# A change to a kernel

A Trainium2 kernel in raw Bass for eight cores. Each change is traced through the code before it is run; then its result is given, and at the end why.

## The inputs

From the reference program:

~~~python
kernel_name = 'mk_conv_seq_d1_conv_nhwc512_d753d5'
_drawn_inputs = setup_inputs
def setup_inputs(seed: int = 0):
    np.random.seed(seed)
    _w = jnp.asarray
    def _rec_inputs():
        import jax
        import jax.numpy as jnp
        _gk = jax.random.key(seed)
        x = -9.26e-05 + 0.9999 * jax.random.normal(jax.random.fold_in(_gk, 1), (8, 96, 96, 512), jnp.float32)
        return x
    x = _rec_inputs()
    def _L0_conv_setup():
        import jax, jax.numpy as jnp
        import numpy as np
        NEG_INF = -1e+30
        def _cc_attention(q, k, v):
            B, H, W, _ = q.shape
            sv = jnp.einsum('bhwc,bgwc->bhwg', q, k)
            eye = jnp.eye(H, dtype=bool)[:, None, :]
            sv = jnp.where(eye, NEG_INF, sv)
            sh = jnp.einsum('bhwc,bhuc->bhwu', q, k)
            a = jax.nn.softmax(jnp.concatenate([sv, sh], axis=-1), axis=-1)
            av, ah = (a[..., :H], a[..., H:H + W])
            yv = jnp.einsum('bhwg,bgwc->bhwc', av, v)
            yh = jnp.einsum('bhwu,bhuc->bhwc', ah, v)
            return yv + yh
        key = jax.random.key(seed)
        ks = jax.random.split(key, 7)
        B, H, W, C = (8, 96, 96, 512)
        c = C // 8
        s = lambda n: 1.0 / np.sqrt(n)
        return {'x': jax.random.normal(ks[0], (B, H, W, C), jnp.float32), 'Wq': jax.random.normal(ks[1], (C, c), jnp.float32) * s(C), 'bq': jnp.zeros((c,), jnp.float32), 'Wk': jax.random.normal(ks[2], (C, c), jnp.float32) * s(C), 'bk': jnp.zeros((c,), jnp.float32), 'Wv': jax.random.normal(ks[3], (C, C), jnp.float32) * s(C), 'bv': jnp.zeros((C,), jnp.float32), 'gamma': jnp.float32(0.5)}
    _L0_conv_all = _L0_conv_setup()
    _L0_conv_in = {k: v for k, v in _L0_conv_all.items() if k in ('Wq', 'bq', 'Wk', 'bk', 'Wv', 'bv', 'gamma', )}
    del _L0_conv_all
    return {
        "x": x,
        "L0_conv_Wq": _L0_conv_in["Wq"],
        "L0_conv_bq": _L0_conv_in["bq"],
        "L0_conv_Wk": _L0_conv_in["Wk"],
        "L0_conv_bk": _L0_conv_in["bk"],
        "L0_conv_Wv": _L0_conv_in["Wv"],
        "L0_conv_bv": _L0_conv_in["bv"],
        "L0_conv_gamma": _L0_conv_in["gamma"],
    }
def setup_inputs(seed=0):
    import zlib
    import numpy as np
    out = dict(_drawn_inputs(seed))
    spreads = {'L0_conv_bq': (0.0, 0.1), 'L0_conv_bk': (0.0, 0.1), 'L0_conv_bv': (0.0, 0.1)}
    factors = {}
    for name, (base, spread) in spreads.items():
        noise = np.random.default_rng([zlib.crc32(name.encode()), seed]).standard_normal(out[name].shape)
        drawn = base * np.exp(spread * noise) if base else spread * noise
        out[name] = jnp.asarray(drawn.astype(out[name].dtype))
    for name, factor in factors.items():
        out[name] = (out[name] * factor).astype(out[name].dtype)
    return out
~~~

## The kernel

This version passes the check below. Parts that the changes do not touch are left out, as marked.

~~~python
import concourse.bass as bass
from concourse import mybir
from contextlib import ExitStack
FP32 = mybir.dt.float32
FP32R = mybir.dt.float32r
BF16 = mybir.dt.bfloat16
ALU = mybir.AluOpType
ACT = mybir.ActivationFunctionType
AX = mybir.AxisListType
NEG_INF = -1e30
P = 128
R = 4
S = 3
CHUNK = 2
DMA_SCRATCH = 1024
LOW_BASE, SBUF_BASE, SBUF_END = DMA_SCRATCH + 128, 16512, 229344
def pipeline(count, steps):
    leads = [lead for lead, _ in steps]
    for t in range(-max(leads), count - min(leads)):
        for lead, step in steps:
            if 0 <= t + lead < count:
                step(t + lead)
def within(step, first, end):
    return lambda i: step(i) if first <= i < end else None
class Place:
    def __init__(self, nc, offset, end):
        self.nc, self.offset, self.end = nc, offset, end
    def tensor(self, name, shape, dtype=FP32):
        size = 4
        for n in shape[1:]:
            size *= n
        t = self.nc.alloc_sbuf_tensor_at(name, shape, dtype, offset=self.offset)
        self.offset += (size + 31) // 32 * 32
        assert self.offset <= self.end, (name, self.offset, self.end)
        return t
def criss_cross_attention(nc, x, xt, w_kq_in, b_kq, w_v_in, b_v, gamma, out):
    H, W, C = x.shape
    GR, _, KC, TOK = xt.shape
    D = w_kq_in.shape[2] // 2
    assert H == W and 2 * D == P and C == KC * P and TOK == R * W and GR * R == H
    L = W
    GC = W // S
    chunks = [range(1)] + [range(i, min(i + CHUNK, GC)) for i in range(1, GC, CHUNK)]
    CH = len(chunks)
    chunk_of = {i: j for j, steps in enumerate(chunks) for i in steps}
    SC = S * CHUNK
    XC = 8
    XR = 2 * R
    XA, HL, QR, PC = 6, 4, 4, 3
    PADS = 6 + XC
    FIRST = 2
    BIAS = GR // 3
    LATE = GR - 3
    EARLY = GC - 6
    FIRST_W_V = GC - KC
    assert FIRST <= XA
    e_scratch = nc.dram_tensor("row_exps", (GR, W, R * L), FP32, kind="Internal").ap()
    kq_at = SBUF_BASE + 4 * KC * H * W
    free_at = kq_at + 4 * H * W
    mixed = Place(nc, SBUF_BASE, kq_at).tensor("mixed", [P, GR, KC, TOK])
    kq = Place(nc, kq_at, free_at).tensor("kq", [P, H * W])
    keep = Place(nc, free_at, SBUF_END)
    ident = keep.tensor("ident", [P, P])
    factor = keep.tensor("factor", [H, W])
    factor_t = keep.tensor("factor_t", [W, H])
    bias_kq = keep.tensor("bias_kq", [P, 1])
    bias_out = keep.tensor("bias_out", [P, KC])
    gam = keep.tensor("gam", [P, 1])
    a = Place(nc, SBUF_BASE, kq_at)
    xa = [a.tensor(f"xa{i}", [P, KC, TOK]) for i in range(XA)]
    xa_hi = [a.tensor(f"xa_hi{i}", [P, KC, TOK], FP32R) for i in range(HL)]
# ... lines 72 to 77 left out
    low = Place(nc, LOW_BASE, SBUF_BASE)
    xc_low = [low.tensor(f"xc{i}", [P, C]) for i in range(2 * S, XC)]
    w_v_raw = low.tensor("w_v_raw", [P, KC, C])
    k_cols = [low.tensor(f"k_cols{i}", [P, S, H]) for i in range(2)]
    b = Place(nc, keep.offset, SBUF_END)
    xc = [b.tensor(f"xc{i}", [P, C]) for i in range(S)]
    q_cols = [b.tensor(f"q_cols{i}", [P, S, H]) for i in range(2)]
# ... lines 85 to 91 left out
    nmax_row = b.tensor("nmax_row", [W, H])
    sum_row = b.tensor("sum_row", [W, H])
    nmax_row_t = b.tensor("nmax_row_t", [H, W])
    sum_row_t = b.tensor("sum_row_t", [H, W])
    c = Place(nc, kq_at, free_at)
    xr = [c.tensor(f"xr{i}", [W, C]) for i in range(R)]
    w_v = [c.tensor(f"w_v_{part}", [P, KC, C], FP32R) for part in ("hi", "lo")]
    e_in = [c.tensor(f"e_in{i}", [W, R, L]) for i in range(2)]
    pt_rows = [c.tensor(f"pt_rows{i}", [L, TOK]) for i in range(2)]
    mix_hi = [c.tensor("mix_hi0", [P, KC, TOK], FP32R)]
    c = Place(nc, keep.offset, SBUF_END)
    xr += [c.tensor(f"xr{i}", [W, C]) for i in range(R, XR)]
    assert XR - R == S + 1 and 4 * C <= 2 * 4 * S * H
    c.offset = keep.offset + S * 4 * C + 2 * 4 * S * H
    mix_hi.append(c.tensor("mix_hi1", [P, KC, TOK], FP32R))
    xo = [c.tensor(f"xo{i}", [P, KC, TOK]) for i in range(2)]
    mix_lo = [nc.alloc_sbuf_tensor_at(f"mix_lo{g}", [P, KC, TOK], FP32R, offset=SBUF_BASE + 4 * g * KC * TOK)
              for g in range(GR)]
    ctx = ExitStack()
    bank = [ctx.enter_context(nc.psum_tensor(f"bank{i}", [P, 512], FP32)) for i in range(8)]
    A_KQ, A_S, IDLE_A = (0, 1, 4), (2, 3, 7), 5
    B_Z, B_PT, B_S, B_NMAX, B_SUM, B_F = (0, 1, 2), 3, (4, 5), 6, 7, 7
    C_Z, C_PT, C_Y = (6, 0, 1, 7), 3, (4, 5, 2)
    def sem(name):
        return ctx.enter_context(nc.semaphore(name))
    def sems(name, n):
        return [sem(f"{name}{i}") for i in range(n)]
    w_kq_loaded = sem("w_kq_loaded")
    w_kq_hi_made = sem("w_kq_hi_made")
    w_kq_lo_made = sem("w_kq_lo_made")
    bias_kq_loaded = sem("bias_kq_loaded")
# ... lines 123 to 126 left out
    wv_hi_made = sem("wv_hi_made")
    wv_lo_made = sem("wv_lo_made")
    idle_made = sem("idle_made")
    zeroed = sem("zeroed")
    consts_made = sem("consts_made")
    padded = sem("padded")
# ... lines 133 to 143 left out
    row_exps_made = sem("row_exps_made")
    row_exps_kept = sem("row_exps_kept")
    nmax_turned = sem("nmax_turned")
    nmax_t_made = sem("nmax_t_made")
    sum_turned = sem("sum_turned")
    sum_t_made = sem("sum_t_made")
    xc_loaded = sems("xc_loaded", XC)
    q_cols_made = sem("q_cols_made")
    k_cols_made = sem("k_cols_made")
    col_scores_made = sem("col_scores_made")
    col_scores_masked = sem("col_scores_masked")
# ... lines 155 to 167 left out
    col_kept = sems("col_kept", S)
    factor_turned = sem("factor_turned")
    factor_t_made = sem("factor_t_made")
# ... lines 171 to 176 left out
    row_added = sem("row_added")
    mix_hi_made = sem("mix_hi_made")
    mix_lo_made = sem("mix_lo_made")
    projected = sem("projected")
# ... lines 181 to 183 left out
    HI_CUT, LO_CUT = 896, 1024
    HI_ACT, HI_DVE, LO_DVE, LO_POOL = slice(0, HI_CUT), slice(HI_CUT, KC * TOK), slice(0, LO_CUT), slice(LO_CUT, KC * TOK)
    def flat(tile):
        return tile[:, :, :].rearrange("c k t -> c (k t)")
    def pieces(g, share):
        return [slice(k * TOK, (k + 1) * TOK) for k in range(KC)] if g < FIRST else [share]
    def split_count(g, k, from_first):
        return KC * g + k + 1 if g < FIRST else (KC * FIRST if from_first else 0) + g - FIRST + 1
    def wait_xa(eng, g, k):
        if g < FIRST:
            eng.wait_ge(xa_first_loaded[KC * g + k], 16)
        else:
            eng.wait_ge(xa_loaded[g % XA], (g // XA + (g % XA >= FIRST)) * 16)
    def wait_hi(eng, g, k):
        if g < FIRST or k * TOK < HI_CUT:
            eng.wait_ge(hi_act_made, split_count(g, k, True))
        if g >= FIRST and (k + 1) * TOK > HI_CUT:
            eng.wait_ge(hi_dve_made, split_count(g, k, False))
    def wait_lo(eng, g, k):
        if g < FIRST or k * TOK < LO_CUT:
            eng.wait_ge(lo_dve_made, split_count(g, k, True))
        if g >= FIRST and (k + 1) * TOK > LO_CUT:
            eng.wait_ge(lo_pool_made, split_count(g, k, False))
    def chunk_cols(j):
        return slice(chunks[j].start * S, chunks[j].stop * S)
    def in_chunk(i, s):
        return (i - chunks[chunk_of[i]].start) * S + s
    def chunk_size(j):
        return len(chunks[j]) * S
    def mixed_col(i, s):
        return mixed[:, :, :, :].rearrange("c g k (r w) -> c w k g r", w=W)[:, i * S + s, :, :, :]
    def mixed_bank(s):
        return bank[B_Z[s]][:, 0:KC * H].rearrange("c (k g r) -> c k g r", k=KC, r=R)
    block = ctx.enter_context(nc.Block())
    @block.sync
    def _(sp):
        sp.dma_start(w_kq_raw[:, :, :], w_kq_in).then_inc(w_kq_loaded, 16)
        for k in range(KC):
            sp.dma_start(xa[0][:, k, :], xt[0][:, k, :]).then_inc(xa_first_loaded[k], 16)
        sp.dma_start(bias_kq[:, :], b_kq).then_inc(bias_kq_loaded, 16)
        def load_xa(g):
            if g >= XA:
                for k in range(KC):
                    wait_lo(sp, g - XA, k)
            if 0 < g < FIRST:
                for k in range(KC):
                    sp.dma_start(xa[g][:, k, :], xt[g][:, k, :]).then_inc(xa_first_loaded[KC * g + k], 16)
            if g >= FIRST:
                sp.dma_start(xa[g % XA][:, :, :], xt[g]).then_inc(xa_loaded[g % XA], 16)
            if g == BIAS:
                sp.dma_start(gam[:, :], gamma.rearrange("(o n) -> o n", o=1).to_broadcast([P, 1])).then_inc(gam_loaded, 16)
                sp.dma_start(bias_out[:, :], b_v).then_inc(bias_out_loaded, 16)
        def wait_col_mixed(n):
            sp.wait_ge(col_mixed[n % S], n // S + 1)
        def load_xc(i, s):
            n = i * S + s
            if n >= XC:
                wait_col_mixed(n - XC)
            sp.dma_start(xc[n % XC][0:H, :], x[:, n, :]).then_inc(xc_loaded[n % XC], 16)
        def keep_exps(g):
            sp.wait_ge(row_exps_made, g + 1)
            sp.dma_start(e_scratch[g], e_rows[g][:, :, :].rearrange("w r l -> w (r l)")).then_inc(row_exps_kept, 16)
        def load_w_v(k):
            sp.dma_start(w_v_raw[:, k, :], w_v_in[:, k, :]).then_inc(w_v_loaded[k], 16)
# ... lines 248 to 256 left out
        def load_row(g, r):
            n = g * R + r
            if g >= 2:
                sp.wait_ge(row_mixed[r], g - 1)
            elif g == 1 and r < S:
                wait_col_mixed(W - XC + (r - W) % XC)
            sp.dma_start(xr[n % XR][:, :], x[n]).then_inc(xr_loaded[n % XR], 16)
        def load_exps(g):
            if g == 0:
                sp.wait_ge(row_exps_kept, GR * 16)
            if g >= 2:
                sp.wait_ge(p_rows_turned, g - 1)
            sp.dma_start(e_in[g % 2][:, :, :].rearrange("w r l -> w (r l)"), e_scratch[g]).then_inc(
                e_in_loaded[g % 2], 16)
        early = ([lambda: load_exps(0)] + [lambda r=r: load_row(0, r) for r in range(R)]
                 + [lambda: load_exps(1), lambda: load_row(1, S)])
        for i in range(2, GC):
            for s in range(S):
                load_xc(i, s)
            if i == EARLY:
                sp.wait_ge(col_scores_made, GC)
            if i >= EARLY:
                early[i - EARLY]()
        early[GC - EARLY]()
        def load_xo(g):
            if g == 0:
                sp.wait_ge(col_mixed[S - 1], GC)
                sp.wait_ge(factor_made, CH)
            if g >= 2:
                sp.wait_ge(stored[g % 2], (g // 2) * 16)
            sp.dma_start(xo[g % 2][:, :, :], xt[g]).then_inc(xo_loaded[g % 2], 16)
        def store_out(g):
            if g < GR - 1:
                sp.wait_ge(out_made, KC * (g + 1))
                sp.dma_start(out[g], xo[g % 2][:, :, :]).then_inc(stored[g % 2], 16)
            else:
                for k in range(KC):
                    sp.wait_ge(out_made, KC * g + k + 1)
                    sp.dma_start(out[g][:, k, :], xo[g % 2][:, k, :]).then_inc(stored[g % 2], 16)
        for r in range(S):
            load_row(1, r)
        def load_xr(g):
            if g >= 2:
                for r in range(R):
                    load_row(g, r)
# ... lines 302 to 305 left out
    def _(pool):
        nc.gpsimd.memset(idle[:, :], 0.0).then_inc(idle_made, 1)
        def split_low(g):
            wait_hi(pool, g, KC - 1)
            if g >= HL:
                pool.wait_ge(kq_made, g - HL + 1)
            nc.gpsimd.tensor_tensor(flat(xa_lo[g % HL])[:, LO_POOL], flat(xa[g % XA])[:, LO_POOL],
                                    flat(xa_hi[g % HL])[:, LO_POOL].bitcast(FP32), ALU.subtract).then_inc(lo_pool_made, 1)
        def make_constants():
            nc.gpsimd.memset(ident[:, :], 0.0)
            nc.gpsimd.memset(diag[:, :], 0.0).then_inc(zeroed, 1)
            pool.wait_ge(zeroed, 1)
            nc.gpsimd.affine_select(out=ident[:, :], in_=ident[:, :], compare_op=ALU.not_equal, fill=1.0, base=0,
                                    pattern=[[-1, P]], channel_multiplier=1)
            nc.gpsimd.affine_select(out=diag[:, :], in_=diag[:, :], compare_op=ALU.not_equal, fill=NEG_INF, base=0,
                                    pattern=[[-1, L]], channel_multiplier=1).then_inc(consts_made, 1)
        make_constants()
        pool.wait_ge(consts_made, 1)
        for i in range(2):
            nc.gpsimd.memset(q_cols[i][D:P, :, :], 0.0).then_inc(padded, 1)
            nc.gpsimd.memset(k_cols[i][D:P, :, :], 0.0).then_inc(padded, 1)
        pool.wait_ge(padded, 4)
        for i in range(2):
            nc.gpsimd.memset(pt_cols[i][L:P, :], 0.0).then_inc(padded, 1)
        for i in range(XC):
            nc.gpsimd.memset(xc[i][H:P, :], 0.0).then_inc(padded, 1)
        pool.wait_ge(padded, PADS)
        for g in range(FIRST, GR):
            split_low(g)
        pool.wait_ge(kq_kept, GR)
        for i in range(GC):
            if i >= 2:
                pool.wait_ge(col_scores_made, i - 1)
            nc.gpsimd.tensor_copy(q_cols[i % 2][0:D, :, :], kq[D:P, :].rearrange("d (h w) -> d w h", w=W)[
                :, i * S:(i + 1) * S, :]).then_inc(q_cols_made, 1)
            nc.gpsimd.tensor_copy(k_cols[i % 2][0:D, :, :], kq[0:D, :].rearrange("d (h w) -> d w h", w=W)[
                :, i * S:(i + 1) * S, :]).then_inc(k_cols_made, 1)
        def normalise_rows(g):
            pool.wait_ge(e_in_loaded[g % 2], (g // 2 + 1) * 16)
            if g == 0:
                pool.wait_ge(factor_t_made, 1)
            nc.gpsimd.tensor_tensor(e_in[g % 2][:, :, :], e_in[g % 2][:, :, :],
                                    factor_t[:, g * R:(g + 1) * R].unsqueeze(2).to_broadcast([W, R, L]),
                                    ALU.mult).then_inc(p_rows_made, 1)
        for g in range(GR):
            normalise_rows(g)
    @block.tensor
    def _(pe):
        def turn(dst, src, n):
            return nc.tensor.transpose(dst, src, ident[0:n, 0:n])
        def stay_warm(products, at):
            for _ in range(products):
                nc.tensor.matmul(bank[at][:, :], idle[:, 0:P], idle[:, :], start=True, stop=True)
        def project_kq(g):
            if g >= len(A_KQ):
                pe.wait_ge(kq_kept, g - len(A_KQ) + 1)
                pe.wait_ge(q_rows_made, g - len(A_KQ) + 1)
            kq_bank = bank[A_KQ[g % len(A_KQ)]][:, 0:TOK]
            if g < FIRST:
# ... lines 365 to 372 left out
            else:
# ... lines 374 to 381 left out
                for k in range(KC):
                    wait_lo(pe, g, k)
                    last = nc.tensor.matmul(kq_bank, w_kq[0][:, k, :], xa_lo[g % HL][:, k, :], start=False, stop=k == KC - 1)
            last.then_inc(kq_made, 1)
        def score_rows(g):
            pe.wait_ge(kq_kept, g + 1)
            pe.wait_ge(q_rows_made, g + 1)
            if g >= len(A_S):
                pe.wait_ge(row_exps_made, g - len(A_S) + 1)
            for r in range(R):
                last = nc.tensor.matmul(bank[A_S[g % len(A_S)]][0:W, r * L:(r + 1) * L], q_rows[g % QR][:, r * W:(r + 1) * W],
                                        kq[0:D, g * TOK + r * W:g * TOK + (r + 1) * W], start=True, stop=True)
            last.then_inc(row_scores_made, 1)
        pe.wait_ge(idle_made, 1)
        stay_warm(9, IDLE_A)
        pe.wait_ge(w_kq_hi_made, 1)
        pipeline(GR, [(0, project_kq), (-1, within(score_rows, 0, 1)), (-2, within(score_rows, 1, LATE)),
                      (-1, within(score_rows, LATE, GR))])
        def score_cols(i):
            if i == 0:
                pe.wait_ge(padded, PADS)
            pe.wait_ge(q_cols_made, i + 1)
            pe.wait_ge(k_cols_made, i + 1)
            if i >= 2:
                pe.wait_ge(col_scores_masked, i - 1)
            for s in range(S):
                last = nc.tensor.matmul(bank[B_S[i % 2]][0:H, s * L:(s + 1) * L], q_cols[i % 2][:, s, :],
                                        k_cols[i % 2][:, s, :], start=True, stop=True)
            last.then_inc(col_scores_made, 1)
        def turn_stats(i):
            if i == 0:
                pe.wait_ge(consts_made, 1)
                pe.wait_ge(row_max_made, GR)
                turn(bank[B_NMAX][0:H, 0:W], nmax_row[:, :], W).then_inc(nmax_turned, 1)
            if i == 2:
                pe.wait_ge(row_exps_made, GR)
                turn(bank[B_SUM][0:H, 0:W], sum_row[:, :], W).then_inc(sum_turned, 1)
        def turn_p_cols(i):
            pe.wait_ge(p_cols_made, chunk_of[i] + 1)
            if i >= 1:
                pe.wait_ge(pt_cols_made, i)
            for s in range(S):
                last = turn(bank[B_PT][0:L, s * H:(s + 1) * H], p_cols[chunk_of[i] % PC][:, in_chunk(i, s), :], H)
            last.then_inc(p_cols_turned, 1)
        def mix_cols(i):
            pe.wait_ge(pt_cols_made, i + 1)
            for s in range(S):
                n = i * S + s
                pe.wait_ge(xc_loaded[n % XC], (n // XC + 1) * 16)
                if i >= 1:
                    pe.wait_ge(col_kept[s], i)
                for k in range(KC):
                    last = nc.tensor.matmul(bank[B_Z[s]][:, k * H:(k + 1) * H], xc[n % XC][:, k * P:(k + 1) * P],
                                            pt_cols[i % 2][:, s * H:(s + 1) * H], start=True, stop=True)
                last.then_inc(col_mixed[s], 1)
        def turn_factor(i):
            if i == GC - 2:
                pe.wait_ge(factor_made, CH)
                pe.wait_ge(sum_t_made, 1)
                turn(bank[B_F][0:W, 0:H], factor[:, :], H).then_inc(factor_turned, 1)
        def turn_p_rows(g):
            pe.wait_ge(p_rows_made, g + 1)
            if g == 0:
                pe.wait_ge(pt_cols_made, GC)
            else:
                pe.wait_ge(pt_rows_made, g)
            for r in range(R):
                last = turn(bank[C_PT][0:L, r * W:(r + 1) * W], e_in[g % 2][:, r, :], W)
            last.then_inc(p_rows_turned, 1)
        def turn_first_rows(i):
            if i == GC - 1:
                turn_p_rows(0)
        BRIDGE_SCORES, BRIDGE_TURN = (0, 2, 2, 1, 2, 1), 3
        def bridge_scores(i):
            if i < len(BRIDGE_SCORES):
                stay_warm(BRIDGE_SCORES[i], B_Z[0])
        def bridge_turn(i):
            if i == 0:
                stay_warm(BRIDGE_TURN, B_Z[0])
        pipeline(GC, [(1, within(turn_p_cols, 2, GC)), (1, turn_factor), (0, turn_first_rows),
                      (0, mix_cols), (1, within(turn_p_cols, 1, 2)), (7, bridge_scores), (6, within(score_cols, 6, 7)),
                      (7, within(score_cols, 0, 6)), (7, within(score_cols, 7, GC)), (7, turn_stats), (3, bridge_turn),
                      (3, within(turn_p_cols, 0, 1))])
        def mix_rows(g):
            pe.wait_ge(pt_rows_made, g + 1)
            for r in range(R):
                if g == 0:
                    pe.wait_ge(*((nmax_t_made, 1), (col_kept[0], GC), (col_kept[1], GC), (factor_t_made, 1))[r])
                else:
                    pe.wait_ge(row_added, (g - 1) * R + r + 1)
                n = g * R + r
                pe.wait_ge(xr_loaded[n % XR], (n // XR + 1) * 16)
                for k in range(KC):
                    last = nc.tensor.matmul(bank[C_Z[r]][:, k * W:(k + 1) * W], xr[n % XR][:, k * P:(k + 1) * P],
                                            pt_rows[g % 2][:, r * W:(r + 1) * W], start=True, stop=True)
                last.then_inc(row_mixed[r], 1)
        def project_v(g):
            pe.wait_ge(mix_hi_made, g + 1)
            if g == 0:
                pe.wait_ge(wv_hi_made, KC)
                pe.wait_ge(wv_lo_made, KC)
            for m in range(KC):
                n = g * KC + m
                if n < len(C_Y):
                    pe.wait_ge(*((col_scores_masked, GC), (col_scores_masked, GC), (col_kept[2], GC))[n])
                else:
                    pe.wait_ge(out_made, n - len(C_Y) + 1)
                y = bank[C_Y[n % len(C_Y)]][:, 0:TOK]
                cols = slice(m * P, (m + 1) * P)
                for k in range(KC):
                    nc.tensor.matmul(y, w_v[0][:, k, cols], mix_hi[g % 2][:, k, :], start=k == 0, stop=False)
                    nc.tensor.matmul(y, w_v[1][:, k, cols], mix_hi[g % 2][:, k, :], start=False, stop=False)
                if m == 0:
                    pe.wait_ge(mix_lo_made, g + 1)
                for k in range(KC):
                    last = nc.tensor.matmul(y, w_v[0][:, k, cols], mix_lo[g][:, k, :], start=False, stop=k == KC - 1)
                last.then_inc(projected, 1)
        pipeline(GR, [(2, within(turn_p_rows, 1, 2)), (1, mix_rows), (2, within(turn_p_rows, 2, GR)), (0, project_v)])
    @block.scalar
    def _(act):
        act.wait_ge(w_kq_loaded, 16)
        nc.scalar.copy(w_kq[0][:, :, :], w_kq_raw[:, :, :]).then_inc(w_kq_hi_made, 1)
        def split_high(g):
            if g >= HL:
                act.wait_ge(kq_made, g - HL + 1)
            for at in pieces(g, HI_ACT):
                wait_xa(act, g, at.start // TOK)
                nc.scalar.copy(flat(xa_hi[g % HL])[:, at], flat(xa[g % XA])[:, at]).then_inc(hi_act_made, 1)
        def keep_kq(g):
            if g == 0:
                act.wait_ge(bias_kq_loaded, 16)
            act.wait_ge(kq_made, g + 1)
            nc.scalar.activation(kq[:, g * TOK:(g + 1) * TOK], bank[A_KQ[g % len(A_KQ)]][:, 0:TOK], ACT.Identity,
                                 bias=bias_kq[:, :]).then_inc(kq_kept, 1)
        def exp_rows(g):
            act.wait_ge(row_max_made, g + 1)
            for r in range(R):
                row = g * R + r
                last = nc.scalar.activation(e_rows[g][:, r, :], bank[A_S[g % len(A_S)]][0:W, r * L:(r + 1) * L], ACT.Exp,
                                            bias=nmax_row[:, row:row + 1], accum_out=sum_row[:, row:row + 1])
            last.then_inc(row_exps_made, 1)
        pipeline(GR, [(0, within(keep_kq, 0, FIRST)), (2, split_high), (-4, within(exp_rows, 0, LATE - 2)),
                      (-3, within(exp_rows, LATE - 2, GR)), (0, within(keep_kq, FIRST, GR))])
        def keep_col(i, s):
            if i == 0 and s == 0:
                act.wait_ge(row_scores_made, GR)
                act.wait_ge(row_exps_kept, GR * 16)
            act.wait_ge(col_mixed[s], i + 1)
            nc.scalar.copy(mixed_col(i, s), mixed_bank(s)).then_inc(col_kept[s], 1)
        def exp_col(i, s):
            j, s = chunk_of[i], in_chunk(i, s)
            p = p_cols[j % PC]
            act.wait_ge(joint_max_made, j + 1)
            nc.scalar.activation(p[:, s, :], p[:, s, :], ACT.Exp, bias=nmax[j % 2][:, s:s + 1],
                                 accum_out=sum_col[j % 2][:, s:s + 1]).then_inc(col_exps_made, 1)
        def shrink_rows(i):
            j = chunk_of[i]
            if i == chunks[j].start:
                act.wait_ge(gap_made, j + 1)
                n = chunk_size(j)
                nc.scalar.activation(shrink[j % 2][:, 0:n], gap[j % 2][:, 0:n], ACT.Exp).then_inc(shrink_made, 1)
        def keep_pt_cols(i):
            act.wait_ge(p_cols_turned, i + 1)
            if i >= 2:
                act.wait_ge(col_mixed[S - 1], i - 1)
            nc.scalar.copy(pt_cols[i % 2][0:L, :], bank[B_PT][0:L, 0:S * H]).then_inc(pt_cols_made, 1)
        def make_w_v_high(i):
            k = i - FIRST_W_V
            if 0 <= k < KC:
                if k == 0:
                    act.wait_ge(gam_loaded, 16)
                act.wait_ge(w_v_loaded[k], 16)
                nc.scalar.activation(w_v[0][:, k, :], w_v_raw[:, k, :], ACT.Copy,
                                     scale=gam[:, :]).then_inc(wv_hi_made, 1)
        def keep_pt_rows(g):
            act.wait_ge(p_rows_turned, g + 1)
            if g >= 2:
                act.wait_ge(row_mixed[R - 1], g - 1)
            nc.scalar.copy(pt_rows[g % 2][:, :], bank[C_PT][0:L, 0:TOK]).then_inc(pt_rows_made, 1)
        def keep_first_pt_rows(i):
            if i == GC - 1:
                keep_pt_rows(0)
        pipeline(GC, [(1, within(keep_pt_cols, 1, GC)), (0, keep_first_pt_rows), (4, lambda i: exp_col(i, 0)),
                      (0, lambda i: keep_col(i, 0)), (4, lambda i: exp_col(i, 1)), (0, lambda i: keep_col(i, 1)),
                      (4, lambda i: exp_col(i, 2)), (4, shrink_rows),
                      (3, within(keep_pt_cols, 0, 1)), (0, make_w_v_high)])
        def split_mix_high(g):
            act.wait_ge(row_added, (g + 1) * R)
            if g >= 2:
                act.wait_ge(projected, (g - 1) * KC)
            nc.scalar.copy(mix_hi[g % 2][:, :, :], mixed[:, g, :, :]).then_inc(mix_hi_made, 1)
        pipeline(GR, [(2, within(keep_pt_rows, 1, GR)), (1, split_mix_high)])
    @block.vector
    def _(dve):
        def split_high(g):
            if g >= HL:
                dve.wait_ge(kq_made, g - HL + 1)
            wait_xa(dve, g, KC - 1)
            nc.vector.tensor_copy(flat(xa_hi[g % HL])[:, HI_DVE], flat(xa[g % XA])[:, HI_DVE]).then_inc(hi_dve_made, 1)
        def split_low(g):
            for at in pieces(g, LO_DVE):
                wait_hi(dve, g, at.start // TOK)
                if g >= FIRST:
                    wait_hi(dve, g, (at.stop - 1) // TOK)
                nc.vector.tensor_tensor(flat(xa_lo[g % HL])[:, at], flat(xa[g % XA])[:, at],
                                        flat(xa_hi[g % HL])[:, at].bitcast(FP32), ALU.subtract).then_inc(lo_dve_made, 1)
        def scale_bias(g):
            if g == BIAS:
                dve.wait_ge(gam_loaded, 16)
                dve.wait_ge(bias_out_loaded, 16)
                nc.vector.tensor_scalar(bias_out[:, :], bias_out[:, :], gam[:, :], None, ALU.mult).then_inc(bias_out_made, 1)
        def max_rows(g):
            dve.wait_ge(row_scores_made, g + 1)
            nc.vector.tensor_reduce(nmax_row[:, g * R:(g + 1) * R],
                                    bank[A_S[g % len(A_S)]][0:W, 0:R * L].rearrange("w (r l) -> w r l", r=R),
                                    axis=AX.X, op=ALU.max, negate=True).then_inc(row_max_made, 1)
        dve.wait_ge(w_kq_hi_made, 1)
        nc.vector.tensor_tensor(w_kq[1][:, :, :], w_kq_raw[:, :, :], w_kq[0][:, :, :].bitcast(FP32),
                                ALU.subtract).then_inc(w_kq_lo_made, 1)
        def move_q_rows(g):
            if g == 0:
                dve.wait_ge(bias_kq_loaded, 16)
            dve.wait_ge(kq_kept, g + 1)
            if g >= QR:
                dve.wait_ge(row_scores_made, g - QR + 1)
            nc.vector.tensor_scalar(q_rows[g % QR][:, :], bank[A_KQ[g % len(A_KQ)]][D:P, 0:TOK], bias_kq[D:P, :], None,
                                    ALU.add).then_inc(q_rows_made, 1)
        pipeline(GR, [(0, within(move_q_rows, 0, 1)), (-1, within(move_q_rows, 1, GR)), (2, within(split_high, FIRST, GR)),
                      (2, split_low), (-3, within(max_rows, 0, LATE)), (-2, within(max_rows, LATE, GR)), (0, scale_bias)])
        def mask_cols(i):
            j = chunk_of[i]
            dve.wait_ge(col_scores_made, i + 1)
            if i == 0:
                dve.wait_ge(consts_made, 1)
            if j >= PC:
                dve.wait_ge(p_cols_turned, chunks[j - PC].stop)
            at = slice(in_chunk(i, 0), in_chunk(i, S))
            nc.vector.tensor_tensor(p_cols[j % PC][:, at, :],
                                    bank[B_S[i % 2]][0:H, 0:S * L].rearrange("h (s l) -> h s l", s=S),
                                    diag[:, :].unsqueeze(1).to_broadcast([H, S, L]), ALU.add).then_inc(col_scores_masked, 1)
        def max_cols(j):
            n = chunk_size(j)
            dve.wait_ge(col_scores_masked, chunks[j].stop)
            nc.vector.tensor_reduce(nmax_col[j % 2][:, 0:n], p_cols[j % PC][:, 0:n, :], axis=AX.X, op=ALU.max,
                                    negate=True).then_inc(col_max_made, 1)
        def turn_sums_back():
            dve.wait_ge(sum_turned, 1)
            nc.vector.tensor_copy(sum_row_t[:, :], bank[B_SUM][0:H, 0:W]).then_inc(sum_t_made, 1)
        def join_max(j):
            n = chunk_size(j)
            if j == 0:
                dve.wait_ge(nmax_turned, 1)
                nc.vector.tensor_copy(nmax_row_t[:, :], bank[B_NMAX][0:H, 0:W]).then_inc(nmax_t_made, 1)
                dve.wait_ge(nmax_t_made, 1)
            dve.wait_ge(col_max_made, j + 1)
            nc.vector.tensor_tensor(nmax[j % 2][:, 0:n], nmax_col[j % 2][:, 0:n], nmax_row_t[:, chunk_cols(j)],
                                    ALU.min).then_inc(joint_max_made, 1)
        def make_gap(j):
            n = chunk_size(j)
            dve.wait_ge(joint_max_made, j + 1)
            nc.vector.tensor_tensor(gap[j % 2][:, 0:n], nmax[j % 2][:, 0:n], nmax_row_t[:, chunk_cols(j)],
                                    ALU.subtract).then_inc(gap_made, 1)
        def scale_row_sums(j):
            n = chunk_size(j)
            if j == 0:
                dve.wait_ge(sum_t_made, 1)
            dve.wait_ge(shrink_made, j + 1)
            nc.vector.tensor_tensor(row_part[j % 2][:, 0:n], shrink[j % 2][:, 0:n], sum_row_t[:, chunk_cols(j)],
                                    ALU.mult).then_inc(row_part_made, 1)
        def add_sums(j):
            n = chunk_size(j)
            dve.wait_ge(row_part_made, j + 1)
            dve.wait_ge(col_exps_made, chunks[j].stop * S)
            nc.vector.tensor_tensor(total[j % 2][:, 0:n], row_part[j % 2][:, 0:n], sum_col[j % 2][:, 0:n], ALU.add).then_inc(total_made, 1)
        def invert_sums(j):
            n = chunk_size(j)
            dve.wait_ge(total_made, j + 1)
            nc.vector.reciprocal(inv[j % 2][:, 0:n], total[j % 2][:, 0:n]).then_inc(inv_made, 1)
        def normalise_cols(j):
            n = chunk_size(j)
            dve.wait_ge(inv_made, j + 1)
            nc.vector.tensor_tensor(p_cols[j % PC][:, 0:n, :], p_cols[j % PC][:, 0:n, :],
                                    inv[j % 2][:, 0:n].unsqueeze(2).to_broadcast([H, n, L]), ALU.mult).then_inc(p_cols_made, 1)
        def make_factor(j):
            n = chunk_size(j)
            nc.vector.tensor_tensor(factor[:, chunk_cols(j)], shrink[j % 2][:, 0:n], inv[j % 2][:, 0:n],
                                    ALU.mult).then_inc(factor_made, 1)
        def keep_last_col(i):
            dve.wait_ge(col_mixed[S - 1], i + 1)
            if i == 0:
                dve.wait_ge(col_kept[0], 1)
            nc.vector.tensor_copy(mixed_col(i, S - 1), mixed_bank(S - 1)).then_inc(col_kept[S - 1], 1)
        def sum_chunk(i):
            if i == chunks[chunk_of[i]].start:
                for step in (scale_row_sums, add_sums, invert_sums, normalise_cols, make_factor):
                    step(chunk_of[i])
        def max_chunk(i):
            if i == chunks[chunk_of[i]].stop - 1:
                for step in (max_cols, join_max, make_gap):
                    step(chunk_of[i])
        def first_chunks(i):
            turn_sums_back()
            for step, j in ((scale_row_sums, 0), (max_cols, 1), (add_sums, 0), (join_max, 1), (invert_sums, 0),
                            (make_gap, 1), (normalise_cols, 0), (make_factor, 0)):
                step(j)
        def turn_factor_back(i):
            if i == GC - 2:
                dve.wait_ge(factor_turned, 1)
                nc.vector.tensor_copy(factor_t[:, :], bank[B_F][0:W, 0:H]).then_inc(factor_t_made, 1)
        def make_w_v_low(i):
            k = i - FIRST_W_V
            if 0 <= k < KC:
                dve.wait_ge(wv_hi_made, k + 1)
                nc.vector.scalar_tensor_tensor(w_v[1][:, k, :], w_v_raw[:, k, :], gam[:, :],
                                               w_v[0][:, k, :].bitcast(FP32), ALU.mult, ALU.subtract).then_inc(
                    wv_lo_made, 1)
        pipeline(GC, [(0, turn_factor_back), (-1, keep_last_col), (3, within(sum_chunk, GC - 1, GC)),
                      (2, within(sum_chunk, 1, GC - 1)), (6, mask_cols),
                      (6, within(max_chunk, 0, 1)), (4, within(first_chunks, 0, 1)),
                      (6, within(max_chunk, chunks[2].start, GC)), (-1, make_w_v_low)])
        def add_rows(g):
            if g == 0:
                for s in range(S):
                    dve.wait_ge(col_kept[s], GC)
            for r in range(R):
                dve.wait_ge(row_mixed[r], g + 1)
                tokens = mixed[:, g, :, r * W:(r + 1) * W]
                nc.vector.tensor_tensor(tokens, bank[C_Z[r]][:, 0:KC * W].rearrange("c (k w) -> c k w", k=KC), tokens,
                                        ALU.add).then_inc(row_added, 1)
        def split_mix_low(g):
            dve.wait_ge(mix_hi_made, g + 1)
            nc.vector.tensor_tensor(mix_lo[g][:, :, :], mixed[:, g, :, :], mix_hi[g % 2][:, :, :].bitcast(FP32),
                                    ALU.subtract).then_inc(mix_lo_made, 1)
        def finish(g, m):
            if g == 0 and m == 0:
                dve.wait_ge(bias_out_made, 1)
            if m == 0:
                dve.wait_ge(xo_loaded[g % 2], (g // 2 + 1) * 16)
            n = g * KC + m
            dve.wait_ge(projected, n + 1)
            nc.vector.scalar_tensor_tensor(xo[g % 2][:, m, :], bank[C_Y[n % len(C_Y)]][:, 0:TOK], bias_out[:, m:m + 1],
                                           xo[g % 2][:, m, :], ALU.add, ALU.add).then_inc(out_made, 1)
        pipeline(GR, [(-1, lambda g: finish(g, KC - 1)), (1, add_rows), (0, lambda g: finish(g, 0)), (1, split_mix_low),
                      (0, lambda g: [finish(g, m) for m in range(1, KC - 1)])])
    ctx.close()
def kernel(x, L0_conv_Wq, L0_conv_bq, L0_conv_Wk, L0_conv_bk, L0_conv_Wv, L0_conv_bv, L0_conv_gamma):
# ... lines 728 to 730 left out
    cores, H, W, C = x.shape
    KC, GR, TOK = C // P, H // R, R * W
    def by_partition(w):
        return np.ascontiguousarray(np.asarray(w).reshape(KC, P, -1).transpose(1, 0, 2))
# ... lines 735 to 744 left out
    args = [nc.dram_tensor(name, in_maps[0][name].shape, FP32, kind="ExternalInput").ap()
            for name in ("x", "xt", "w_kq", "b_kq", "w_v", "b_v", "gamma")]
    out = nc.dram_tensor("out", (GR, P, KC, TOK), FP32, kind="ExternalOutput").ap()
# ... lines 748 to 752 left out
~~~

## The check

Each version is built for the chip and then run in the instruction-level simulator with its race detector on. The run must end, and the outputs must be finite and agree with the reference within bounds. A version can fail by a data race, a semaphore race, a deadlock, NaN or inf, wrong values, a read of memory that it has not written, or a refusal by the build. The simulator fills memory that was never written with NaN and refuses most reads of bytes that still belong to an earlier tile.

## Change 1, to the kernel above

~~~diff
--- before.py
+++ after.py
@@ -47,7 +47,7 @@
     XC = 8
     XR = 2 * R
     XA, HL, QR, PC = 6, 4, 4, 3
-    PADS = 6 + XC
+    PADS = 2 + XC
     FIRST = 2
     BIAS = GR // 3
     LATE = GR - 3
@@ -57,7 +57,7 @@
     e_scratch = nc.dram_tensor("row_exps", (GR, W, R * L), FP32, kind="Internal").ap()
     kq_at = SBUF_BASE + 4 * KC * H * W
     free_at = kq_at + 4 * H * W
-    mixed = Place(nc, SBUF_BASE, kq_at).tensor("mixed", [P, GR, KC, TOK])
+    mixed = Place(nc, SBUF_BASE, kq_at).tensor("mixed", [P, KC, W, H])
     kq = Place(nc, kq_at, free_at).tensor("kq", [P, H * W])
     keep = Place(nc, free_at, SBUF_END)
     ident = keep.tensor("ident", [P, P])
@@ -105,12 +105,16 @@
     c.offset = keep.offset + S * 4 * C + 2 * 4 * S * H
     mix_hi.append(c.tensor("mix_hi1", [P, KC, TOK], FP32R))
     xo = [c.tensor(f"xo{i}", [P, KC, TOK]) for i in range(2)]
-    mix_lo = [nc.alloc_sbuf_tensor_at(f"mix_lo{g}", [P, KC, TOK], FP32R, offset=SBUF_BASE + 4 * g * KC * TOK)
-              for g in range(GR)]
+    low = Place(nc, LOW_BASE, SBUF_BASE)
+    mix_sum = [low.tensor(f"mix_sum{i}", [P, KC, TOK]) for i in range(2)]
+    mix_lo = [nc.alloc_sbuf_tensor_at(f"mix_lo{i}", [P, KC, TOK], FP32R, offset=LOW_BASE + 4 * i * KC * TOK)
+              for i in range(2)]
     ctx = ExitStack()
     bank = [ctx.enter_context(nc.psum_tensor(f"bank{i}", [P, 512], FP32)) for i in range(8)]
     A_KQ, A_S, IDLE_A = (0, 1, 4), (2, 3, 7), 5
-    B_Z, B_PT, B_S, B_NMAX, B_SUM, B_F = (0, 1, 2), 3, (4, 5), 6, 7, 7
+    B_Z, B_PT, B_S = (0, 1, 2), 3, (4, 5, 6, 7)
+    NMAX_AT, SUM_AT = slice(S * H, S * H + W), slice(S * H + W, S * H + 2 * W)
+    F_AT = slice(S * H, S * H + H)
     C_Z, C_PT, C_Y = (6, 0, 1, 7), 3, (4, 5, 2)
     def sem(name):
         return ctx.enter_context(nc.semaphore(name))
@@ -211,9 +215,9 @@
     def chunk_size(j):
         return len(chunks[j]) * S
     def mixed_col(i, s):
-        return mixed[:, :, :, :].rearrange("c g k (r w) -> c w k g r", w=W)[:, i * S + s, :, :, :]
+        return mixed[:, :, i * S + s, :]
     def mixed_bank(s):
-        return bank[B_Z[s]][:, 0:KC * H].rearrange("c (k g r) -> c k g r", k=KC, r=R)
+        return bank[B_Z[s]][:, 0:KC * H].rearrange("c (k h) -> c k h", k=KC)
     block = ctx.enter_context(nc.Block())
     @block.sync
     def _(sp):
@@ -322,10 +326,6 @@
         make_constants()
         pool.wait_ge(consts_made, 1)
         for i in range(2):
-            nc.gpsimd.memset(q_cols[i][D:P, :, :], 0.0).then_inc(padded, 1)
-            nc.gpsimd.memset(k_cols[i][D:P, :, :], 0.0).then_inc(padded, 1)
-        pool.wait_ge(padded, 4)
-        for i in range(2):
             nc.gpsimd.memset(pt_cols[i][L:P, :], 0.0).then_inc(padded, 1)
         for i in range(XC):
             nc.gpsimd.memset(xc[i][H:P, :], 0.0).then_inc(padded, 1)
@@ -333,13 +333,17 @@
         for g in range(FIRST, GR):
             split_low(g)
         pool.wait_ge(kq_kept, GR)
-        for i in range(GC):
-            if i >= 2:
-                pool.wait_ge(col_scores_made, i - 1)
-            nc.gpsimd.tensor_copy(q_cols[i % 2][0:D, :, :], kq[D:P, :].rearrange("d (h w) -> d w h", w=W)[
-                :, i * S:(i + 1) * S, :]).then_inc(q_cols_made, 1)
-            nc.gpsimd.tensor_copy(k_cols[i % 2][0:D, :, :], kq[0:D, :].rearrange("d (h w) -> d w h", w=W)[
-                :, i * S:(i + 1) * S, :]).then_inc(k_cols_made, 1)
+        kq_by_col = kq[:, :].rearrange("d (h w) -> d w h", w=W)
+        def gather_cols(u):
+            if u >= 2:
+                pool.wait_ge(col_scores_made, 2 * (u - 1))
+            for part in range(2):
+                cols = slice((2 * u + part) * S, (2 * u + part + 1) * S)
+                half = slice(part * D, (part + 1) * D)
+                nc.gpsimd.tensor_copy(q_cols[u % 2][half, :, :], kq_by_col[D:P, cols, :]).then_inc(q_cols_made, 1)
+                nc.gpsimd.tensor_copy(k_cols[u % 2][half, :, :], kq_by_col[0:D, cols, :]).then_inc(k_cols_made, 1)
+        for u in range(GC // 2):
+            gather_cols(u)
         def normalise_rows(g):
             pool.wait_ge(e_in_loaded[g % 2], (g // 2 + 1) * 16)
             if g == 0:
@@ -397,25 +401,35 @@
         pe.wait_ge(w_kq_hi_made, 1)
         pipeline(GR, [(0, project_kq), (-1, within(score_rows, 0, 1)), (-2, within(score_rows, 1, LATE)),
                       (-1, within(score_rows, LATE, GR))])
-        def score_cols(i):
-            if i == 0:
-                pe.wait_ge(padded, PADS)
+        def score_col(i, s):
+            u, half = i // 2, slice((i % 2) * D, (i % 2 + 1) * D)
+            last = nc.tensor.matmul(bank[B_S[i % 4]][0:H, s * L:(s + 1) * L], q_cols[u % 2][half, s, :],
+                                    k_cols[u % 2][half, s, :], start=True, stop=True)
+            if s == S - 1:
+                last.then_inc(col_scores_made, 1)
+        def score_first_cols(i):
             pe.wait_ge(q_cols_made, i + 1)
             pe.wait_ge(k_cols_made, i + 1)
-            if i >= 2:
-                pe.wait_ge(col_scores_masked, i - 1)
             for s in range(S):
-                last = nc.tensor.matmul(bank[B_S[i % 2]][0:H, s * L:(s + 1) * L], q_cols[i % 2][:, s, :],
-                                        k_cols[i % 2][:, s, :], start=True, stop=True)
-            last.then_inc(col_scores_made, 1)
+                score_col(i, s)
+        def score_two_cols(i):
+            if i % 2:
+                return
+            pe.wait_ge(q_cols_made, i + 2)
+            pe.wait_ge(k_cols_made, i + 2)
+            if i >= 4:
+                pe.wait_ge(col_scores_masked, i - 2)
+            for s in range(S):
+                score_col(i, s)
+                score_col(i + 1, s)
         def turn_stats(i):
             if i == 0:
                 pe.wait_ge(consts_made, 1)
                 pe.wait_ge(row_max_made, GR)
-                turn(bank[B_NMAX][0:H, 0:W], nmax_row[:, :], W).then_inc(nmax_turned, 1)
+                turn(bank[B_PT][0:H, NMAX_AT], nmax_row[:, :], W).then_inc(nmax_turned, 1)
             if i == 2:
                 pe.wait_ge(row_exps_made, GR)
-                turn(bank[B_SUM][0:H, 0:W], sum_row[:, :], W).then_inc(sum_turned, 1)
+                turn(bank[B_PT][0:H, SUM_AT], sum_row[:, :], W).then_inc(sum_turned, 1)
         def turn_p_cols(i):
             pe.wait_ge(p_cols_made, chunk_of[i] + 1)
             if i >= 1:
@@ -424,6 +438,8 @@
                 last = turn(bank[B_PT][0:L, s * H:(s + 1) * H], p_cols[chunk_of[i] % PC][:, in_chunk(i, s), :], H)
             last.then_inc(p_cols_turned, 1)
         def mix_cols(i):
+            if i == 0:
+                pe.wait_ge(padded, PADS)
             pe.wait_ge(pt_cols_made, i + 1)
             for s in range(S):
                 n = i * S + s
@@ -438,7 +454,7 @@
             if i == GC - 2:
                 pe.wait_ge(factor_made, CH)
                 pe.wait_ge(sum_t_made, 1)
-                turn(bank[B_F][0:W, 0:H], factor[:, :], H).then_inc(factor_turned, 1)
+                turn(bank[B_PT][0:W, F_AT], factor[:, :], H).then_inc(factor_turned, 1)
         def turn_p_rows(g):
             pe.wait_ge(p_rows_made, g + 1)
             if g == 0:
@@ -459,14 +475,15 @@
             if i == 0:
                 stay_warm(BRIDGE_TURN, B_Z[0])
         pipeline(GC, [(1, within(turn_p_cols, 2, GC)), (1, turn_factor), (0, turn_first_rows),
-                      (0, mix_cols), (1, within(turn_p_cols, 1, 2)), (7, bridge_scores), (6, within(score_cols, 6, 7)),
-                      (7, within(score_cols, 0, 6)), (7, within(score_cols, 7, GC)), (7, turn_stats), (3, bridge_turn),
+                      (0, mix_cols), (1, within(turn_p_cols, 1, 2)), (7, bridge_scores), (7, within(score_first_cols, 0, 2)),
+                      (7, within(score_two_cols, 2, 6)), (6, within(score_two_cols, 6, 8)), (7, within(score_two_cols, 8, GC)),
+                      (7, turn_stats), (3, bridge_turn),
                       (3, within(turn_p_cols, 0, 1))])
         def mix_rows(g):
             pe.wait_ge(pt_rows_made, g + 1)
             for r in range(R):
                 if g == 0:
-                    pe.wait_ge(*((nmax_t_made, 1), (col_kept[0], GC), (col_kept[1], GC), (factor_t_made, 1))[r])
+                    pe.wait_ge(*((col_scores_masked, GC), (col_kept[0], GC), (col_kept[1], GC), (col_scores_masked, GC))[r])
                 else:
                     pe.wait_ge(row_added, (g - 1) * R + r + 1)
                 n = g * R + r
@@ -494,7 +511,7 @@
                 if m == 0:
                     pe.wait_ge(mix_lo_made, g + 1)
                 for k in range(KC):
-                    last = nc.tensor.matmul(y, w_v[0][:, k, cols], mix_lo[g][:, k, :], start=False, stop=k == KC - 1)
+                    last = nc.tensor.matmul(y, w_v[0][:, k, cols], mix_lo[g % 2][:, k, :], start=False, stop=k == KC - 1)
                 last.then_inc(projected, 1)
         pipeline(GR, [(2, within(turn_p_rows, 1, 2)), (1, mix_rows), (2, within(turn_p_rows, 2, GR)), (0, project_v)])
     @block.scalar
@@ -569,7 +586,7 @@
             act.wait_ge(row_added, (g + 1) * R)
             if g >= 2:
                 act.wait_ge(projected, (g - 1) * KC)
-            nc.scalar.copy(mix_hi[g % 2][:, :, :], mixed[:, g, :, :]).then_inc(mix_hi_made, 1)
+            nc.scalar.copy(mix_hi[g % 2][:, :, :], mix_sum[g % 2][:, :, :]).then_inc(mix_hi_made, 1)
         pipeline(GR, [(2, within(keep_pt_rows, 1, GR)), (1, split_mix_high)])
     @block.vector
     def _(dve):
@@ -617,7 +634,7 @@
                 dve.wait_ge(p_cols_turned, chunks[j - PC].stop)
             at = slice(in_chunk(i, 0), in_chunk(i, S))
             nc.vector.tensor_tensor(p_cols[j % PC][:, at, :],
-                                    bank[B_S[i % 2]][0:H, 0:S * L].rearrange("h (s l) -> h s l", s=S),
+                                    bank[B_S[i % 4]][0:H, 0:S * L].rearrange("h (s l) -> h s l", s=S),
                                     diag[:, :].unsqueeze(1).to_broadcast([H, S, L]), ALU.add).then_inc(col_scores_masked, 1)
         def max_cols(j):
             n = chunk_size(j)
@@ -626,12 +643,12 @@
                                     negate=True).then_inc(col_max_made, 1)
         def turn_sums_back():
             dve.wait_ge(sum_turned, 1)
-            nc.vector.tensor_copy(sum_row_t[:, :], bank[B_SUM][0:H, 0:W]).then_inc(sum_t_made, 1)
+            nc.vector.tensor_copy(sum_row_t[:, :], bank[B_PT][0:H, SUM_AT]).then_inc(sum_t_made, 1)
         def join_max(j):
             n = chunk_size(j)
             if j == 0:
                 dve.wait_ge(nmax_turned, 1)
-                nc.vector.tensor_copy(nmax_row_t[:, :], bank[B_NMAX][0:H, 0:W]).then_inc(nmax_t_made, 1)
+                nc.vector.tensor_copy(nmax_row_t[:, :], bank[B_PT][0:H, NMAX_AT]).then_inc(nmax_t_made, 1)
                 dve.wait_ge(nmax_t_made, 1)
             dve.wait_ge(col_max_made, j + 1)
             nc.vector.tensor_tensor(nmax[j % 2][:, 0:n], nmax_col[j % 2][:, 0:n], nmax_row_t[:, chunk_cols(j)],
@@ -687,7 +704,7 @@
         def turn_factor_back(i):
             if i == GC - 2:
                 dve.wait_ge(factor_turned, 1)
-                nc.vector.tensor_copy(factor_t[:, :], bank[B_F][0:W, 0:H]).then_inc(factor_t_made, 1)
+                nc.vector.tensor_copy(factor_t[:, :], bank[B_PT][0:W, F_AT]).then_inc(factor_t_made, 1)
         def make_w_v_low(i):
             k = i - FIRST_W_V
             if 0 <= k < KC:
@@ -703,14 +720,17 @@
             if g == 0:
                 for s in range(S):
                     dve.wait_ge(col_kept[s], GC)
+                dve.wait_ge(wv_lo_made, KC)
+            if g >= 2:
+                dve.wait_ge(projected, (g - 1) * KC)
             for r in range(R):
                 dve.wait_ge(row_mixed[r], g + 1)
-                tokens = mixed[:, g, :, r * W:(r + 1) * W]
-                nc.vector.tensor_tensor(tokens, bank[C_Z[r]][:, 0:KC * W].rearrange("c (k w) -> c k w", k=KC), tokens,
-                                        ALU.add).then_inc(row_added, 1)
+                nc.vector.tensor_tensor(mix_sum[g % 2][:, :, r * W:(r + 1) * W],
+                                        bank[C_Z[r]][:, 0:KC * W].rearrange("c (k w) -> c k w", k=KC),
+                                        mixed[:, :, :, g * R + r], ALU.add).then_inc(row_added, 1)
         def split_mix_low(g):
             dve.wait_ge(mix_hi_made, g + 1)
-            nc.vector.tensor_tensor(mix_lo[g][:, :, :], mixed[:, g, :, :], mix_hi[g % 2][:, :, :].bitcast(FP32),
+            nc.vector.tensor_tensor(mix_lo[g % 2][:, :, :], mix_sum[g % 2][:, :, :], mix_hi[g % 2][:, :, :].bitcast(FP32),
                                     ALU.subtract).then_inc(mix_lo_made, 1)
         def finish(g, m):
             if g == 0 and m == 0:
~~~

### Trace

1. The diff, hunk by hunk.
   - `PADS` goes from 14 to 10. `mixed` becomes `[P, KC, W, H]`.
   - `mix_sum` x2 is added at `LOW_BASE`, and `mix_lo` shrinks to two tensors at the same offsets.
   - `B_S` becomes banks 4, 5, 6, 7. The turned nmax, sums and factor move into bank 3 (`B_PT`) at `NMAX_AT` = 288:384, `SUM_AT` = 384:480 and `F_AT` = 288:384.
   - `mixed_col` and `mixed_bank` take the new layout.
   - Pool drops the q/k pad memsets, and `gather_cols` fills both 64-partition halves.
   - PE scores with K = 64 halves, through `score_first_cols` and `score_two_cols`. `padded` is now waited for in `mix_cols(0)`.
   - The `mix_rows(0)` waits change. `project_v`, `split_mix_high`, `add_rows` and `split_mix_low` use `mix_sum` and `mix_lo[g % 2]`.
   - DVE reads bank `i % 4`, and the stats from bank 3.

2. Counts. H = W = 96, L = 96, R = 4, GR = 24, S = 3, GC = 32, KC = 4, TOK = 384. The Pool memsets left on `padded` are 2 for `pt_cols` and 8 for `xc`, which is 10 = `PADS`. PE's first reader of those tails is `mix_cols(0)`, which waits for it. Nothing reads unwritten q/k halves, because each matmul takes only `half`.

3. Low memory. Each `mix_sum` is 4*384*4 = 6144 bytes, so they span 1152..7296 and 7296..13440. The old tenants are xc6 and xc7 at 1152..5248 and `w_v_raw` at 5248..13440; `k_cols` starts at 13440. There is no overlap with `k_cols`, and the end is under 16512. Can `add_rows(0)` overwrite live `xc` or `w_v_raw`? It waits `col_kept[s] >= 32` for all s, which follows every `col_mixed`, and `wv_lo_made >= 4`, which follows both readers of `w_v_raw`. That closes it.

4. `mix_sum` reuse. `add_rows(2)` waits `projected >= 4`, so group 0 has finished with `mix_lo[0]`. ACT's read of `mix_sum[0]` precedes `mix_hi_made >= 1`, which `split_mix_low(0)` waited for. The middle trip g = 12 waits `projected >= 44`, and g = 23 waits 88. Could the wait deadlock? In tick t, `finish(t-1, 3)` already waits `projected >= 4t`, and `add_rows(t+1)` asks for the same 4t. No new cycle arises. The in-place subtract waits `mix_hi_made`, which ACT raises after `row_added`, so the sums are complete.

5. Layout of `mixed`. Column n is written at `[:, :, n, :]`, shape [P, 4, 96], from a bank view (k h). `add_rows` reads `mixed[:, :, :, g*R + r]` as [P, 4, 96] over w, against a bank view (k w). Row h = g*4 + r matches. One input is PSUM and one SBUF, which is legal for VectorE. The values are right. The region's readers in phase A are held by the unchanged `row_scores_made >= 24` and `row_exps_kept >= 384`.

6. Gather and scores. `gather_cols(2)` waits `col_scores_made >= 2`, which frees slot 0 (columns 0 and 1). The last trip, u = 15, waits 28, which frees slot 1. `score_two_cols(4)` needs `col_scores_masked >= 2`, so banks 4 and 5 are free; i = 30 needs 28. The row halves 0..63 and 64..127 are two row tiles, which the Trainium skill's PSUM page forbids in one bank at the same time. Here i and i+1 go to different banks (4/5 or 6/7), and a bank's next user waits for the mask. i = 6 is called once at lead 6, and i = 7 returns at `if i % 2`. Fine.

7. Who used banks 3, 6 and 7 before phase B? `A_S = (2, 3, 7)`: g = 21 uses bank 2, g = 22 bank 3, g = 23 bank 7. Each is read by DVE `max_rows` and then by ACT `exp_rows`, in columns 0:384. Bank 6 was idle.

8. Does PE know that `exp_rows(22)` is done before it writes bank 3? PE's last such wait is in `score_rows(23)`: `pe.wait_ge(row_exps_made, g - len(A_S) + 1)` = 21, which covers g = 0..20. At tick -7 PE runs `score_first_cols(0)` and then `turn_stats(0)`, which waits `consts_made` and `row_max_made >= 24`, and writes `bank[B_PT][0:H, NMAX_AT]`, columns 288:384 of bank 3. `exp_rows(22)` reads `bank[3][0:W, 288:384]` for r = 3.

9. Can another chain close that? `q_cols_made` comes from Pool after `kq_kept >= 24`. ACT's pipeline gives `keep_kq(23)` at tick 23, while `exp_rows(22)` stands at tick 25 (lead -3), later in ACT's order. So `kq_kept` does not cover it. `row_max_made >= 24` comes from DVE, which never waits for `row_exps_made`. SP's `keep_exps` hands nothing to PE here. Before the change this turn went to unused bank 6, and so needed no such wait. The write is therefore unordered with ACT's read of the same bytes.

10. Bank 7: `score_two_cols(2)` at tick -5 writes column group 3 to `B_S[3]` = 7. It waits only `q_cols_made >= 4` and `k_cols_made >= 4`, and Pool's u = 1 waits for no scores. The wait `row_exps_made >= GR` sits in `turn_stats(2)`, listed after it in the same tick. `exp_rows(23)`, ACT tick 26, is unordered with this write too: a second instance.

11. Sharing bank 3 later. `turn_stats(2)` writes 384:480 without waiting `nmax_t_made`, while DVE's `join_max(0)` copies 288:384. The columns are disjoint but the bank and quadrants are the same, which the PSUM page counts as a collision between engines. Likewise `turn_factor(30)` follows `turn_p_cols(30)` in bank 3 while ACT's `keep_pt_cols(30)` may be reading it; `factor_made` and `sum_t_made` say nothing of that copy. Both are open.

12. The `mix_rows(0)` waits: bank 6 and bank 7 were last read by the masks, and `col_scores_masked >= 32` covers both. Bank 3 for `turn_p_rows(0)` is covered for ACT by `pt_cols_made >= 32`. For DVE's factor copy, `p_rows_made` follows Pool's `factor_t_made` wait. Those close.

13. Weighing. The arithmetic, space and slot counts hold. The faults are all orders in PSUM, and the first met is `turn_stats(0)` writing bank 3 against ACT's `exp_rows(22)` reading the same columns, followed by bank 7 against `exp_rows(23)`. No semaphore chain joins either pair, so a race detector should report them whatever the timing. Wrong exps could follow only on some schedules, so they rank behind the race. The forecast is a data race. Lines left out of `project_kq` come before the last `score_rows` and could not order an exp that depends on it for g = 23.

Verdict before the run: it fails with a data race (chance of passing: 5 in 100).

### Result

The version failed with a data race.

~~~text
PsumBankConflict: PSUM bank conflict (core 0): PE WRITE(bank3) and the earlier Activation READ(bank3) both use PSUM bank 3, partitions 0-31, and nothing orders them: the earlier instruction is Activation instruction #147 and engine PE is only synchronized with Activation instructions through #139.
Prior Instruction I-5026 : ACT Activation out=[dt.float32@e_rows22_91_set+288:[[384, 96], [1, 96]], dt.float32@sum_row_118_set+91:[[96, 96], [1, 1]]] in=[dt.float32@bank3_set+288:[[512, 96], [1, 96]], dt.float32@nmax_row_117_set+91:[[96, 96], [1, 1]], 1, 0] func=ActivationFunctionType.Exp  update:S[row_exps_made]++1
Current Instruction I-1816 :  PE Matmult out=[dt.float32@bank3_set+288:[[512, 96], [1, 96]]] in=[dt.float32@ident_45_set:[[128, 96], [1, 96]], dt.float32@nmax_row_117_set:[[96, 96], [1, 96]]] start_tensor_calc=True stop_tensor_calc=True is_transpose=True tile_size=(128, 128) tile_position=(0, 0)  update:S[nmax_turned]++1
~~~

## Trying a fix

Step 8 found it: the PE write is `turn_stats(0)`'s transpose into `bank3` at +288, and Activation instruction #147 is `exp_rows(22)` for row 91; PE is synchronized only through #139. The edits also close steps 10 and 11, plus `turn_p_cols(31)` against the factor copy.

~~~diff
--- before.py
+++ after.py
@@ -427,10 +427,13 @@
                 pe.wait_ge(consts_made, 1)
                 pe.wait_ge(row_max_made, GR)
+                pe.wait_ge(row_exps_made, GR)
                 turn(bank[B_PT][0:H, NMAX_AT], nmax_row[:, :], W).then_inc(nmax_turned, 1)
             if i == 2:
-                pe.wait_ge(row_exps_made, GR)
+                pe.wait_ge(nmax_t_made, 1)
                 turn(bank[B_PT][0:H, SUM_AT], sum_row[:, :], W).then_inc(sum_turned, 1)
         def turn_p_cols(i):
             pe.wait_ge(p_cols_made, chunk_of[i] + 1)
+            if i == GC - 1:
+                pe.wait_ge(factor_t_made, 1)
             if i >= 1:
                 pe.wait_ge(pt_cols_made, i)
@@ -455,4 +458,5 @@
                 pe.wait_ge(factor_made, CH)
                 pe.wait_ge(sum_t_made, 1)
+                pe.wait_ge(pt_cols_made, i + 1)
                 turn(bank[B_PT][0:W, F_AT], factor[:, :], H).then_inc(factor_turned, 1)
         def turn_p_rows(g):
~~~

Waiting for all 24 exps in `turn_stats(0)` frees banks 3 and 7, since `score_two_cols(2)` comes two ticks later. The other waits separate the bank 3 copies from PE's writes. The risk is a cycle: `join_max(0)` needs only `nmax_turned` and early scores, `keep_pt_cols(30)` needs `mix_cols(28)`, and the factor copy needs PE's tick 29, all earlier. A hidden fault in the new layout or a left-out line remains possible, but a pass is likely. Chance of passing: 88 in 100.

The patched version passed the check.

The patched version passed, in the simulator and not on a chip. It cures the fault, but no run tested its four waits apart. `turn_stats(0)` needs 23 exps for bank 3; it waits for 24, which bank 7 needs at `score_two_cols(2)`. So that turn and `score_first_cols(1)` no longer overlap `exp_rows(23)`.

## Why change 1 failed

The rule that decides the case is on the Trainium skill's PSUM page: two engines on one bank and quadrant must be ordered, whatever columns they touch. Before the change the transpose went to bank 6, which phase A does not use, so no wait on the exps was needed. If the accesses overlap, a chip raises `PSUM_COLLISION` and reads can be wrong. Whether they would overlap in time is not run.

The trace in hindsight. Steps 8 and 9 decided it, and the message confirms their pair. Step 10's second fault, bank 7 against `exp_rows(23)`, is real by the printed waits but no message named it; in the patched version the wait for 24 exps in `turn_stats(0)` covers it. Step 11's two pairs in bank 3 are likewise open by the code and not named by a message; the patched version orders both. The step did not list a third, DVE's factor copy against `turn_p_cols(31)`, which the patch orders too. The pass fits the closures of steps 2 to 6 and 12. The remark in step 13 on left-out lines speaks of g = 23 only. It holds for the reported pair too: PE runs `project_kq(23)` before `score_rows(22)`, so no wait left out there can be for `exp_rows(22)`.

To carry over. When a PSUM result is moved to another bank, list that bank's last readers and writers on every other engine and find the wait that covers each; a maximum's semaphore from DVE does not cover ACT's later read of the same scores. Then do the same for every later user of the same quadrants of the bank, even in other columns.
